# Slot counts for the layer-1 norm statistics tiles in the fused graph-attention and graph-convolution kernel

A Trainium2 kernel in Tile, reviewed for correctness before it was run.

## The reference

~~~python
import numpy as np
import jax
import jax.numpy as jnp
def _softmax(x, axis=-1):
    return jax.nn.softmax(x, axis=axis)
def _gelu(x):
    return jax.nn.gelu(x, approximate=True)
def _silu(x):
    return jax.nn.silu(x)
def _sigmoid(x):
    return jax.nn.sigmoid(x)
def _layernorm(x, axis=-1, eps=1e-5):
    m = jnp.mean(x, axis=axis, keepdims=True)
    v = jnp.var(x, axis=axis, keepdims=True)
    return (x - m) / jnp.sqrt(v + eps)
def _scatter_add(tgt, idx, src, axis=0):
    return tgt.at[idx].add(src)
def _segment_sum(src, seg, n):
    return jax.ops.segment_sum(src, seg, n)
kernel_name = 'mk_adj_resnorm_d2_adj_1024_38a92d'
def setup_inputs(seed: int = 0):
    np.random.seed(seed)
    _w = jnp.asarray
    def _rec_inputs():
        import jax
        import jax.numpy as jnp
        _gk = jax.random.key(seed)
        x = -0.0003929 + 0.9999 * jax.random.normal(jax.random.fold_in(_gk, 1), (32, 512, 1024), jnp.float32)
        _w = (1.0 + jnp.arange(512, dtype=jnp.float32)) ** -0.5
        _w = _w / _w.mean()
        _pij = jnp.clip(0.0625 * _w[:, None] * _w[None, :], 0.0, 1.0)
        _a = jax.random.uniform(jax.random.fold_in(_gk, 2), (512, 512)) < _pij
        _a = jnp.logical_or(_a, jnp.swapaxes(_a, -1, -2))
        _a = jnp.logical_or(_a, jnp.eye(512, dtype=bool))
        _af = _a.astype(jnp.float32)
        _af = _af * jax.random.uniform(jax.random.fold_in(_gk, 3), (512, 512), jnp.float32, 0.05, 0.198159)
        adj = _af
        return x, adj
    x, adj = _rec_inputs()
    def _L0_gnn_setup():
        import jax, jax.numpy as jnp
        import numpy as np
        NEG_SLOPE = 0.01
        key = jax.random.key(seed)
        k1, k2, k3, k4, k5 = jax.random.split(key, 5)
        B, C, N, O = (32, 512, 1024, 512)
        x = jax.random.normal(k1, (B, C, N), dtype=jnp.float32)
        wq = jax.random.normal(k2, (C,), dtype=jnp.float32) * (1.0 / np.sqrt(C))
        wk = jax.random.normal(k3, (C,), dtype=jnp.float32) * (1.0 / np.sqrt(C))
        wm = jax.random.normal(k4, (O, C), dtype=jnp.float32) * (1.0 / np.sqrt(C))
        bm = jax.random.normal(k5, (O,), dtype=jnp.float32) * 0.01
        return {'x': x, 'wq': wq, 'wk': wk, 'wm': wm, 'bm': bm}
    _L0_gnn_all = _L0_gnn_setup()
    _L0_gnn_in = {k: v for k, v in _L0_gnn_all.items() if k in ('wq', 'wk', 'bm', )}
    del _L0_gnn_all
    def _L1_gnn_setup():
        import jax, jax.numpy as jnp
        import numpy as np
        DIM = 199
        K_HOP = 3
        def _khop_support(n, k):
            A = np.eye(n, dtype=np.float64)
            idx = np.arange(n)
            A[idx, (idx + 1) % n] = 1.0
            A[(idx + 1) % n, idx] = 1.0
            S = np.linalg.matrix_power(A, k)
            return (S > 0).astype(np.float32)
        key = jax.random.key(seed)
        kx, kk = jax.random.split(key)
        batch, n, f = (256, DIM, 1024)
        x = jax.random.normal(kx, (batch, n, f), dtype=jnp.float32)
        support = jnp.asarray(_khop_support(n, K_HOP))
        limit = float(np.sqrt(6.0 / (n + n)))
        kernel = jax.random.uniform(kk, (n, n), minval=-limit, maxval=limit, dtype=jnp.float32)
        bias = jnp.zeros((f,), dtype=jnp.float32)
        return {'x': x, 'support': support, 'kernel': kernel, 'bias': bias}
    _L1_gnn_all = _L1_gnn_setup()
    _L1_gnn_in = {k: v for k, v in _L1_gnn_all.items() if k in ('bias', )}
    del _L1_gnn_all
    return {
        "x": x,
        "adj": adj,
        "L0_gnn_wq": _L0_gnn_in["wq"],
        "L0_gnn_wk": _L0_gnn_in["wk"],
        "L0_gnn_bm": _L0_gnn_in["bm"],
        "L1_gnn_bias": _L1_gnn_in["bias"],
    }
def reference(x, adj, L0_gnn_wq, L0_gnn_wk, L0_gnn_bm, L1_gnn_bias):
    import jax
    import jax.numpy as jnp
    def _L0_gnn_ref(x, wq, wk, wm, bm):
        import jax, jax.numpy as jnp
        import numpy as np
        NEG_SLOPE = 0.01
        q = jnp.einsum('c,bcn->bn', wq, x)
        k = jnp.einsum('c,bcn->bn', wk, x)
        scores = q[:, None, :] + k[:, :, None]
        scores = jnp.where(scores > 0, scores, NEG_SLOPE * scores)
        att = jax.nn.softmax(scores, axis=-1)
        agg = jnp.einsum('bcn,bmn->bcm', x, att)
        out = jnp.einsum('oc,bcm->bom', wm, agg) + bm[None, :, None]
        return jax.nn.relu(out)
    def _L1_gnn_ref(x, support, kernel, bias):
        import jax, jax.numpy as jnp
        import numpy as np
        DIM = 199
        K_HOP = 3
        def _khop_support(n, k):
            A = np.eye(n, dtype=np.float64)
            idx = np.arange(n)
            A[idx, (idx + 1) % n] = 1.0
            A[(idx + 1) % n, idx] = 1.0
            S = np.linalg.matrix_power(A, k)
            return (S > 0).astype(np.float32)
        W = support * kernel
        out = jnp.einsum('bnf,nm->bmf', x, W)
        out = out + bias
        return out
    x = _layernorm(x + _L0_gnn_ref(x, L0_gnn_wq, L0_gnn_wk, adj, L0_gnn_bm), axis=-1)
    x = _layernorm(x + _L1_gnn_ref(x, adj, adj, L1_gnn_bias), axis=-1)
    return x
~~~

## The kernel before

This version deadlocked:

~~~text
DeadlockException: Deadlock detected!
Tile oB_0_1042 (needed by I-1043, InstMatmult from kernel.py::550) is waiting for a slot of tag 'B' of pool 'ps' (bufs=1); all of that tag's slots are held by qb_2_993.
If the tiles on a line above must be live at the same time, raise bufs= for their tag or give some of them another tag.
  line 987, in kernel: with _tile.TileContext(nc) as tc:
~~~

~~~python
from contextlib import ExitStack
import concourse.bass as bass
import concourse.tile as tile
from concourse import mybir
from concourse.masks import make_identity
from concourse._compat import with_exitstack
F32 = mybir.dt.float32
BF16 = mybir.dt.bfloat16
I8 = mybir.dt.int8
U32 = mybir.dt.uint32
AF = mybir.ActivationFunctionType
ALU = mybir.AluOpType
AX = mybir.AxisListType
NEG_SLOPE = 0.01
EPS = 1e-5
TINY = 2.0**-126
FAR = -1e30
@with_exitstack
def gat_gcn_resnorm_kernel(
    ctx: ExitStack,
    tc: tile.TileContext,
    x: bass.AP,
    adj: bass.AP,
    wq: bass.AP,
    wk: bass.AP,
    bm: bass.AP,
    bias: bass.AP,
    out: bass.AP,
):
    nc = tc.nc
    P = 128
    B, C, N = x.shape
    CT = C // P
    NT = N // P
    H = 512
    NH = N // H
    CE = C // 2 + 1
    ZW = C + 2
    ZB = ZW + 1
    SC = 32.0
    G = P // 2
    RH = 60
    R = 2 * RH
    NB = N // R + 1
    LAST = N - (NB - 1) * R
    TL = 48
    NS = 2 * ((NB - 1) * RH + TL)
    const = ctx.enter_context(tc.tile_pool(name="const", bufs=1))
    tpool = ctx.enter_context(tc.tile_pool(name="tpool", bufs=2))
    small = ctx.enter_context(tc.tile_pool(name="small", bufs=3))
    single = ctx.enter_context(tc.tile_pool(name="single", bufs=1))
    ps = ctx.enter_context(tc.tile_pool(name="ps", bufs=1, space=bass.MemoryType.PSUM))
    dram = ctx.enter_context(tc.tile_pool(name="dram", bufs=1, space=bass.MemoryType.DRAM))
    ident = const.tile([P, P], F32, name="ident")
    make_identity(nc, ident)
    mhalf = const.tile([P, 1], F32, name="mhalf")
    nc.vector.memset(mhalf, -0.5)
    adj_sb = const.tile([P, CT, C], F32, name="adj_sb")
    nc.sync.dma_start(out=adj_sb, in_=adj.rearrange("(r p) c -> p r c", p=P))
    xall = const.tile([P, 3, CT, N], F32, name="x")
    yall = const.tile([P, CT, N], F32, name="y")
    vall = const.tile([P, CT, N], F32, name="v")
    vec = vall[0 : 3 * CT, CT - 1, 0:P]
    for i, a in enumerate((wq, wk, bm)):
        nc.scalar.dma_start(
            out=vec[i * CT : (i + 1) * CT, :], in_=a.rearrange("(t p) -> t p", p=P)
        )
    nbm = const.tile([P, CT], F32, name="nbm")
    seeds = const.tile([P, 2, H], BF16, name="seeds")
    nc.vector.memset(seeds, 0.0)
    ones = const.tile([P, 1], BF16, name="ones")
    nc.vector.memset(ones, 1.0)
    tri = const.tile([P, 2, G], F32, name="tri")
    nc.vector.memset(tri, 1.0)
    for half in range(2):
        p0 = half * G
        nc.gpsimd.affine_select(
            out=tri[p0 : p0 + G, 0, :], in_=tri[p0 : p0 + G, 0, :], pattern=[[-2, G]],
            compare_op=ALU.is_ge, fill=0.0, base=half * RH, channel_multiplier=1,
        )
        nc.gpsimd.affine_select(
            out=tri[p0 : p0 + G, 1, :], in_=tri[p0 : p0 + G, 1, :], pattern=[[2, G]],
            compare_op=ALU.is_ge, fill=0.0, base=-2 - half * RH, channel_multiplier=-1,
        )
    nc.vector.memset(tri[:, :, 0:1], 1.0)
    for row, i in ((0, 0), (G, 1)):
        nc.vector.memset(tri[row : row + 1, i, :], 1.0)
        nc.vector.memset(tri[row : row + 1, 1 - i, :], 0.0)
    el = const.tile([P, 2], F32, name="el")
    nc.vector.memset(el[:, 0:1], 1.0)
    nc.vector.memset(el[:, 1:2], NEG_SLOPE)
    nc.vector.memset(el[0:1, :], 0.0)
    nc.vector.memset(el[G : G + 1, :], 0.0)
    nel = const.tile([P, 2], F32, name="nel")
    nc.vector.tensor_scalar(nel, el, -1.0, None, ALU.mult)
    first = const.tile([P, 2 * N - P], BF16, name="first")
    nc.vector.memset(first, TINY)
    nc.gpsimd.affine_select(
        out=first, in_=first, pattern=[[-1, 2 * N - P]], compare_op=ALU.is_ge,
        fill=0.0, base=N - P - 1, channel_multiplier=1,
    )
    zrow = const.tile([P, NT, ZW], F32, name="zrow")
    zs = const.tile([P, NB, ZB], F32, name="zs")
    nc.vector.memset(zs, 0.0)
    nc.vector.memset(zs[:, :, 0:1], FAR)
    nc.vector.memset(zs[:, :, C + 1 : ZW], 1.0)
    for row in (0, G):
        nc.vector.memset(zs[row : row + 1, :, C + 1 : ZW], 0.0)
    xs, vs = {}, {}
    for b in range(B):
        xs[b] = xall[:, b % 3]
        vs[b] = vall if b < B - 2 else xall[:, (b - 1) % 3]
    def load(b, ct):
        nc.sync.dma_start(out=xs[b][:, ct, :], in_=x[b, ct * P : (ct + 1) * P, :])
    for b in range(3):
        for ct in range(CT):
            load(b, ct)
        if b == 1:
            nc.sync.dma_start(out=yall[:, 0], in_=bias.partition_broadcast(P))
    tdb = [dram.tile([3 * NS, ZW], F32, name=f"td{i}", tag=f"td{i}") for i in range(2)]
    for td in tdb:
        nc.sync.dma_start(
            out=td.rearrange("(s u) c -> s u c", u=3)[N:NS, 0, :], in_=zs[P + N - NS : P, 0, 0:ZW]
        )
        odd = td.rearrange("(s w u) c -> s w (u c)", w=2, u=3)
        for r in range(0, NS // 2, P):
            n = min(P, NS // 2 - r)
            nc.sync.dma_start(
                out=odd[r : r + n, 1, ZW : 3 * ZW].rearrange("p (j c) -> p j c", j=2),
                in_=zs[0:n, 0:2, 0:ZW],
            )
    wb = const.tile([P, 7, CT // 2, CE], F32, name="wb")
    w1 = adj_sb
    left, right = slice(0, CE), slice(CE, ZW)
    def bank(tag, shape, name):
        return ps.tile(shape, F32, name=name, tag=tag)
    def turn_weights():
        pt = bank("T", [P, N], "pt_v")
        nc.tensor.transpose(pt[:, 0 : 3 * CT], vec, ident[0 : 3 * CT, 0 : 3 * CT])
        for i in range(2):
            nc.vector.tensor_copy(wb[:, 2 * i + 1, :, 0], pt[:, 2 * i : 2 * i + 2])
            nc.vector.tensor_copy(wb[:, 2 * i, :, CE - 1], pt[:, CT + 2 * i : CT + 2 * i + 2])
        nc.vector.tensor_scalar(nbm, pt[:, 2 * CT : 3 * CT], -1.0, None, ALU.mult)
        for ct in (2, 3, 0, 1):
            pt = bank("ABCT"[ct], [P, C], f"pt_{ct}")
            for ot in range(CT):
                nc.tensor.transpose(
                    pt[:, ot * P : (ot + 1) * P], adj_sb[:, ot, ct * P : (ct + 1) * P], ident
                )
            i = 2 * (ct // 2)
            nc.vector.tensor_copy(wb[:, i, ct % 2, 0 : CE - 1], pt[:, C // 2 : C])
            nc.scalar.copy(wb[:, i + 1, ct % 2, 1:CE], pt[:, 0 : C // 2])
        for to, of, less in ((4, 1, 0), (5, 3, 4), (6, 2, 5), (1, 3, 1)):
            nc.vector.tensor_tensor(wb[:, to], wb[:, of], wb[:, less], ALU.subtract)
    def seed_bias():
        part = yall[:, 1, 0:H].bitcast(BF16)
        b0 = yall[:, 0]
        nc.vector.tensor_tensor(b0[:, H:N], b0[:, H:N], b0[:, 0:H], ALU.subtract)
        for i, row in enumerate((0, 32, 64)):
            nc.vector.tensor_copy(part, b0)
            nc.vector.tensor_copy(
                seeds[row : row + 1].rearrange("p h c -> p (h c)"), part[row : row + 1]
            )
            if i < 2:
                nc.vector.tensor_tensor(b0, b0, part, ALU.subtract)
    lo, hi = slice(0, H), slice(H, N)
    C2 = C // 2
    ws = const.tile([P, 3, CT // 2, C2], F32, name="ws")
    a11, a12 = w1[:, 0 : CT // 2, 0:C2], w1[:, CT // 2 : CT, 0:C2]
    a21, a22 = w1[:, 0 : CT // 2, C2:C], w1[:, CT // 2 : CT, C2:C]
    def square_weights():
        nc.vector.scalar_tensor_tensor(w1, adj_sb, SC, adj_sb, ALU.mult, ALU.mult)
        for ct in range(CT):
            w = w1[:, ct, ct * P : (ct + 1) * P]
            nc.vector.scalar_tensor_tensor(w, ident, SC, w, ALU.mult, ALU.add)
        nc.vector.tensor_tensor(ws[:, 0], a21, a22, ALU.add)
        nc.vector.tensor_tensor(ws[:, 1], ws[:, 0], a11, ALU.subtract)
        nc.vector.tensor_tensor(ws[:, 2], a12, ws[:, 1], ALU.subtract)
        nc.vector.tensor_tensor(a21, a11, a21, ALU.subtract)
    quarters = {
        "A11": a11, "A12": a12, "A22": a22,
        "S1": ws[:, 0], "S2": ws[:, 1], "S3": a21, "S4": ws[:, 2],
    }
    lq = const.tile([P, 2 * NB * G], F32, name="lq")
    lw = lq.rearrange("p (k g) -> p k g", g=G)
    rows = const.tile([P, NT, 3 * ZW], F32, name="rows")
    info = {}
    ranks = {}
    due = {}
    us = {}
    ops = {}
    zps = {}
    tabs = {}
    tds = {}
    mixes = {}
    bws = {}
    qbs = {}
    junks = {}
    tops = {}
    halves = {
        "P1": ("A11", 0, "A"), "P2": ("A12", 2, "C"), "P3": ("S4", 3, "B"), "P4": ("A22", 6, "A"),
        "P5": ("S1", 4, "B"), "P6": ("S2", 5, "A"), "P7": ("S3", 1, "A"),
    }
    order = [
        (g, f"P{p}", i)
        for g, p in (
            (0, 2), (0, 1), (0, 5), (0, 6), (0, 3), (0, 7), (1, 2), (0, 4),
            (1, 5), (1, 1), (1, 3), (1, 6), (1, 7), (1, 4),
        )
        for i in range(2)
    ]
    NP = len(order)
    Q = 2 * P
    def side(b, g, name):
        xb = xs[b]
        if name[0] == "A":
            c, n = (int(i) - 1 for i in name[1:])
            n, c = c, n
            return xb[:, 2 * c : 2 * c + 2, n * H + g * Q : n * H + (g + 1) * Q]
        i = int(name[1]) - 1
        if g == 1 and b > 2:
            return rows[:, i, :].rearrange("p (u c) -> p u c", u=3)[:, 0:3:2, 0:Q]
        of = vall if g == 1 else yall
        return of[:, 2:4, i * Q : (i + 1) * Q]
    def mix(b, g, *some, by=nc.vector):
        for i in some:
            of, op, more = {
                1: ("A21", ALU.add, "A22"), 2: ("S1", ALU.subtract, "A11"),
                3: ("A11", ALU.subtract, "A21"), 4: ("A12", ALU.subtract, "S2"),
            }[i]
            by.tensor_tensor(side(b, g, f"S{i}"), side(b, g, of), side(b, g, more), op)
    def project(b, i, j=None):
        for g, name, m in order[i : i + 1 if j is None else j]:
            a, w, at = halves[name]
            first = name in ("P1", "P2", "P5")
            if first and m == 0:
                zps[g, at] = bank(at, [P, 2, H], f"zp_{at}_{b}_{g}")
            for c in range(2):
                nc.tensor.matmul(
                    zps[g, at][:, m, 0:CE],
                    side(b, g, a)[:, c, m * P : (m + 1) * P],
                    wb[:, w, c, :],
                    start=first and c == 0,
                    stop=c == 1,
                    skip_group_check=not first,
                )
    def keep(b, g, *some):
        for what in some:
            at, half, n, seen = {
                "p1": ("A", right, 0, False), "p5": ("B", left, 4, False),
                "u2": ("A", left, 0, False), "11": ("C", right, 0, True),
                "12": ("B", left, 0, True), "22": ("A", left, 4, True), "21": ("A", right, 4, False),
            }[what]
            to = zrow[:, n + 2 * g : n + 2 * g + 2, half]
            of = zps[g, at][:, :, 0:CE]
            if seen:
                nc.vector.tensor_tensor(to, of, to, ALU.add)
            else:
                nc.scalar.copy(to, of)
    def peak(b):
        tops[b] = small.tile([P, 1], F32, name=f"q8_{b}", tag="q8")
        nc.vector.tensor_reduce(tops[b], zrow[:, :, 0], AX.X, ALU.max)
        info[b] = small.tile([P, NT], F32, name=f"kc_{b}", tag="kc")
    def ends(b):
        nc.vector.tensor_copy(info[b][1], zrow[:, :, C + 1])
        nc.vector.memset(zrow[:, :, C + 1], 1.0)
    def spread(b, to="lq"):
        qb = bank("B", [P, N], f"qb_{b}")
        for nt in range(NT):
            nc.tensor.transpose(
                qb[:, nt * P : (nt + 1) * P], zrow[:, nt, 0:1].to_broadcast([P, P]), ident
            )
        mx = bank("C", [P, N], f"mx_{b}")
        nc.tensor.transpose(mx[:, 0:P], tops.pop(b).to_broadcast([P, P]), ident)
        qmax = small.tile([P, 1], F32, name=f"qmax_{b}", tag="qmax")
        bw = small.tile([P, 2], F32, name=f"bw_{b}", tag="bw")
        nc.vector.tensor_reduce(qmax, mx[:, 0:P], AX.X, ALU.max)
        nc.vector.tensor_scalar(bw, nel, qmax, None, ALU.mult)
        if to == "v":
            qs = vall[:, b, :]
            nc.scalar.copy(qs, qb)
            qb = qs
        else:
            qs = lq[:, 0:N]
            nc.scalar.copy(qs, qb)
        td = tdb[b % 2]
        rank = single.tile([P, NT], F32, name=f"rank_{b}", tag="rank")
        ranki = single.tile([P, NT], U32, name=f"ranki_{b}", tag="ranki")
        sgn = single.tile([P, NT], F32, name=f"sgn_{b}", tag="sgn")
        ranks[b] = (rank, ranki)
        tds[b] = td
        bws[b] = bw
        info[b] = (qs, info[b], sgn, qmax)
        qbs[b] = qb
        junk = yall[:, 1] if b < 2 else tpool.tile([P, ZW], F32, name=f"junk_{b}", tag="ts")
        junks[b] = junk.bitcast(I8)
    def place(b, *some, turned=None):
        rank, ranki = ranks[b]
        qs = qbs[b]
        for nt in some:
            o = N - P - nt * P
            lt = junks[b][:, 0:N]
            nc.vector.scalar_tensor_tensor(
                lt, qs, zrow[:, nt, 0:1], first[:, o : o + N],
                ALU.subtract, ALU.is_lt, accum_out=rank[:, nt : nt + 1],
            )
        if turned is None:
            turned = some
        if not turned:
            return
        n0, n1 = turned[0], turned[-1] + 1
        nc.vector.tensor_scalar(ranki[:, n0:n1], rank[:, n0:n1], 3.0, None, ALU.mult)
    def send(b, nt):
        td, ranki = tds[b], ranks[b][1]
        sc = nc.gpsimd.indirect_dma_start(
            out=td[:, :],
            out_offset=bass.IndirectOffsetOnAxis(ap=ranki[:, nt : nt + 1], axis=0),
            in_=zrow[:, nt, :],
            in_offset=None,
            bounds_check=3 * N - 3,
            oob_is_err=False,
        )
        tc.declare_no_dep(sc.ins, group=f"sc_{b}", reason="ranks are distinct")
        tc.add_to_no_dep_group(f"sc_{b}", sc.ins)
    def count(b, nt):
        qs, kc, sgn, qmax = info[b]
        sg = junks[b][:, N : 2 * N]
        nc.scalar.activation(
            sg, qs, AF.Sign, bias=kc[:, nt : nt + 1], accum_out=sgn[:, nt : nt + 1]
        )
    def share(b):
        qs, kc, sgn, qmax = info[b]
        half = single.tile([P, NT], U32, name=f"half_{b}", tag="half")
        nc.vector.tensor_scalar(half, sgn, -0.25, 0.25 * N - 0.25, ALU.mult, ALU.add)
        idx = single.tile([P, NT], U32, name=f"idx_{b}", tag="idx")
        nc.vector.tensor_scalar(idx, half, 2.0, None, ALU.mult)
        t = single.tile([P, 2, NT], F32, name=f"tk_{b}", tag="tk")
        nc.vector.tensor_scalar(t[:, 0, :], kc, qmax, 0.0, ALU.add, ALU.min)
        nc.vector.tensor_scalar(t[:, 1, :], kc, qmax, 0.0, ALU.add, ALU.max)
        tl = single.tile([P, NT], F32, name=f"tl_{b}", tag="tl")
        nc.vector.scalar_tensor_tensor(tl, t[:, 0, :], NEG_SLOPE, t[:, 1, :], ALU.mult, ALU.add)
        ac = single.tile([P, NT, 3], F32, name=f"ac_{b}", tag="ac")
        nc.scalar.activation(ac[:, :, 1], t[:, 0, :], AF.Exp, scale=1.0 - NEG_SLOPE)
        nc.scalar.activation(ac[:, :, 2], t[:, 1, :], AF.Exp, scale=NEG_SLOPE - 1.0)
        info[b] = (idx, ac, kc, tl)
    def fetch(b):
        zd = tds[b].rearrange("(s u) c -> s u c", u=3)
        full = zd[0 : (NB - 1) * R, 0, :].rearrange("(j q p) c -> q p j c", q=2, p=RH)
        for half in range(2):
            r = (NB - 1) * R + half * RH
            n = min(RH, N - r)
            nc.sync.dma_start(
                out=zs[half * G + 1 : half * G + 1 + n, NB - 1, 0:ZW], in_=zd[r : r + n, 0, :]
            )
        for j0, j1 in ((0, 2), (NB - 2, NB - 1), (2, NB - 2)):
            for half in range(2):
                nc.sync.dma_start(
                    out=zs[half * G + 1 : half * G + 1 + RH, j0:j1, 0:ZW],
                    in_=full[half, :, j0:j1, :],
                )
    def weigh(b, part, by=nc.vector):
        bw = bws[b]
        if part == 0:
            w = single.tile([P, 2, NB], F32, name=f"w_{b}", tag="w")
            tabs[b] = w
        w = tabs[b]
        some = ((NB - 2, NB), (0, 2)) if part == 0 else ((0, NB - 2), (2, NB))
        for i, (j0, j1) in enumerate(some):
            nc.scalar.activation(
                w[:, i, j0:j1], zs[:, j0:j1, 0], AF.Exp,
                bias=bw[:, i : i + 1], scale=el[:, i : i + 1],
            )
        for i, (j0, j1) in enumerate(some):
            if part == 1:
                j0, j1 = max(j0, 1), min(j1, NB - 1)
            k = j0 - 1 if i == 0 else NB - 1 + j0
            by.tensor_tensor(
                lw[:, k : k + j1 - j0],
                tri[:, i, :].unsqueeze(1).to_broadcast([P, j1 - j0, G]),
                w[:, i, j0:j1].unsqueeze(2).to_broadcast([P, j1 - j0, G]),
                ALU.mult,
            )
        if part == 1:
            ends = w.rearrange("p i j -> p (i j)")[:, 0 : 2 * NB : 2 * NB - 1]
            nc.vector.tensor_tensor(
                lw[:, 2 * NB - 2 :], tri, ends.unsqueeze(2).to_broadcast([P, 2, G]), ALU.mult
            )
    def table(b, step, by=nc.gpsimd, on=None):
        td = tds[b].rearrange("(s w u) c -> s w u c", w=2, u=3)
        tp = bank("T", [P, 2, H], f"tp_{b}_{step}")
        js = (NB - 1 - step, step)
        ks = (js[0] - 1 if js[0] else 2 * NB - 2, 2 * NB - 1 if js[1] == NB - 1 else NB - 1 + js[1])
        for h in range(2):
            for i, j in enumerate(js):
                nc.tensor.matmul(
                    tp[i * G : (i + 1) * G, h, 0:CE], lw[:, ks[i], :],
                    zs[:, j, 1 + h * CE : 1 + (h + 1) * CE], start=True, stop=True,
                )
        if step < NB // 2:
            ts = tpool.tile([P, ZW], F32, name=f"ts_{b}_{step}", tag="ts")
        else:
            ts = zs[:, NB - 1 - step if step < NB - 1 else NB // 2 + 1, 1:ZB]
        nc.scalar.copy(ts.rearrange("p (h c) -> p h c", h=2), tp[:, :, 0:CE])
        for i, j in enumerate(js):
            to = j - 1 + 2 * i
            if 0 <= to < NB and i == 0:
                by.tensor_copy(zs[0:1, to, 1:ZW], ts[0:1, 0 : ZW - 1])
            elif 0 <= to < NB and on is not None:
                on.tensor_copy(zs[G : G + 1, to, 1:ZW], ts[G : G + 1, 0 : ZW - 1])
            elif 0 <= to < NB:
                nc.scalar.copy(zs[G : G + 1, to, 1:ZW], ts[G : G + 1, 0 : ZW - 1])
        for i, j in enumerate(js):
            n = RH if j < NB - 1 else TL
            nc.sync.dma_start(
                out=td[j * RH : j * RH + n, 0, 1 + i, 1:ZW],
                in_=ts[i * G + 1 : i * G + 1 + n, 0 : ZW - 1],
            )
    def pick(b, mt):
        idx = info[b][0]
        nc.gpsimd.indirect_dma_start(
            out=rows[:, mt, :],
            out_offset=None,
            in_=tds[b].rearrange("(s u) c -> s (u c)", u=3),
            in_offset=bass.IndirectOffsetOnAxis(ap=idx[:, mt : mt + 1], axis=0),
            bounds_check=N,
            oob_is_err=False,
        )
    def own(b, k0=0, k1=NT):
        idx, ac, kc, tl = info[b]
        if k0 == 0:
            g = rows.rearrange("p k (u c) -> p k u c", u=3)
            ra = single.tile([P, NT, 3], F32, name=f"ra_{b}", tag="ra")
            mixes[b] = (g, ra)
        g, ra = mixes[b]
        n, ks = k1 - k0, slice(k0, k1)
        t = single.tile([P, NT], F32, name=f"s_{b}_{k0}", tag="s")[:, 0:n]
        nc.vector.tensor_tensor(t, g[:, ks, 0, 0], kc[:, ks], ALU.add)
        nc.vector.scalar_tensor_tensor(t, t, NEG_SLOPE, t, ALU.mult, ALU.max)
        nc.vector.tensor_tensor(t, t, tl[:, ks], ALU.subtract)
        nc.scalar.activation(ac[:, ks, 0], t, AF.Exp)
    def norm(b, k0=0, k1=NT):
        idx, ac, kc, tl = info[b]
        g, ra = mixes[b]
        n, ks = k1 - k0, slice(k0, k1)
        den = single.tile([P, NT], F32, name=f"den_{b}_{k0}", tag="den")[:, 0:n]
        nc.vector.tensor_tensor(ra[:, ks], g[:, ks, :, C + 1], ac[:, ks], ALU.mult)
        nc.vector.tensor_reduce(den, ra[:, ks], AX.X, ALU.add)
        nc.vector.reciprocal(den, den)
        nc.vector.tensor_tensor(
            ra[:, ks], ac[:, ks], den.unsqueeze(2).to_broadcast([P, n, 3]), ALU.mult
        )
    def shares(b, k0=0, k1=NT):
        own(b, k0, k1)
        norm(b, k0, k1)
    def scale(b, some):
        g, ra = mixes[b]
        for k in some:
            u = g[:, k, 1, 1 : C + 1]
            nc.scalar.activation(u, u, AF.Copy, scale=ra[:, k, 1:2])
    def gain(b, some):
        g, ra = mixes[b]
        for i in (2, 0):
            for k in some:
                u = g[:, k, 1, 1 : C + 1]
                nc.vector.scalar_tensor_tensor(
                    u, g[:, k, i, 1 : C + 1], ra[:, k, i : i + 1], u, ALU.mult, ALU.add
                )
        for k in some:
            us.setdefault(b, []).append(g[:, k, 1, 1 : C + 1])
    def stats(key, t):
        who = "_".join(str(i) for i in key)
        st = small.tile([P, NH, 6], F32, name=f"st_{who}", tag="st")
        for h in range(NH):
            nc.vector.bn_stats(st[:, h, :], t[:, h * H : (h + 1) * H])
        mv = small.tile([P, 2], F32, name=f"mv_{who}", tag="mv")
        nc.vector.bn_aggr(mv, st)
        due[key] = [t, mv]
    def root(*key):
        mv = due[key][1]
        rs = small.tile([P, 1], F32, name="rs_" + "_".join(str(i) for i in key), tag="rs")
        nc.gpsimd.tensor_scalar(rs, mv[:, 1:2], EPS, None, ALU.add)
        nc.gpsimd.tensor_tensor(rs, rs, mhalf, ALU.pow)
        due[key].append(rs)
    def shift(*key):
        t, mv, rs = due[key]
        nb = small.tile([P, 1], F32, name="nb_" + "_".join(str(i) for i in key), tag="nb")
        nc.vector.scalar_tensor_tensor(nb, mv[:, 0:1], -1.0, rs, ALU.mult, ALU.mult)
        due[key].append(nb)
    def apply(*key, by=None):
        t, mv, rs, nb = due.pop(key)
        if by is None:
            nc.scalar.activation(t, t, AF.Identity, bias=nb, scale=rs)
        else:
            by.tensor_scalar(t, t, rs, nb, ALU.mult, ALU.add)
    def turn(b, ot, at="C"):
        ub = us[b]
        op = bank(at, [P, N], f"op_{b}_{ot}")
        for mt in range(NT):
            nc.tensor.transpose(
                op[:, mt * P : (mt + 1) * P], ub[mt][:, ot * P : (ot + 1) * P], ident
            )
        tops[b, ot] = op
    def add(b, ot):
        sm = small.tile([P, 1], F32, name=f"sm_{b}_{ot}", tag="sm")
        nc.vector.scalar_tensor_tensor(
            yall[:, ot], tops.pop((b, ot)), nbm[:, ot : ot + 1], xs[b][:, ot], ALU.max, ALU.add,
            accum_out=sm,
        )
        due[0, b, ot] = sm
    def settle(b, ot):
        sm = due[0, b, ot]
        nm, sq, r = (
            small.tile([P, 1], F32, name=f"{i}_{b}_{ot}", tag=i) for i in ("nm", "sq", "r")
        )
        nc.scalar.activation(nm, sm, AF.Copy, scale=-1.0 / N)
        nc.scalar.activation(xs[b][:, ot], yall[:, ot], AF.Square, bias=nm, accum_out=sq)
        nc.gpsimd.tensor_scalar(r, sq, N * EPS, None, ALU.add)
        nc.gpsimd.tensor_tensor(r, r, mhalf, ALU.pow)
        due[0, b, ot] = nm, r
    def finish(b, ot):
        nm, r = due.pop((0, b, ot))
        nb = small.tile([P, 1], F32, name=f"nb_{b}_{ot}", tag="nb0")
        nc.scalar.activation(nb, nm, AF.Copy, scale=r)
        nc.scalar.activation(yall[:, ot], yall[:, ot], AF.Identity, bias=nb, scale=r)
    y1, y2 = yall[:, 0 : CT // 2], yall[:, CT // 2 : CT]
    parts = {
        "Y11": y1[:, :, lo], "Y12": y1[:, :, hi], "Y21": y2[:, :, lo], "Y22": y2[:, :, hi],
        "T3": y1[:, :, hi], "T4": y1[:, :, lo],
    }
    def part(b, name):
        if name in parts:
            return parts[name]
        i = int(name[1]) - 1
        if b < B - 2:
            u = rows[:, 5 + i, :].rearrange("p (u c) -> p u c", u=3)
            return u[:, 0:3:2, 0:H]
        return vall[:, i, :].rearrange("p (a f) -> p a f", f=H)
    def sums(b, *some):
        for name in some:
            of, less = {
                "T1": ("Y12", "Y11"), "T2": ("Y22", "T1"), "T3": ("Y22", "Y12"), "T4": ("Y21", "T2"),
            }[name]
            nc.vector.tensor_tensor(part(b, name), part(b, of), part(b, less), ALU.subtract)
    def layer1(b):
        v = vs[b]
        row = {"u": slice(0, CT // 2), "v": slice(CT // 2, CT)}
        def seed(at):
            o = ops[b, at] = bank(at, [P, 2, H], f"o{at}_{b}")
            for m in range(2):
                nc.tensor.matmul(o[:, m, :], ones.to_broadcast([P, P]), seeds[:, "AB".index(at), :], start=True, stop=True)
        def make(w, y, at, m, some=range(CT // 2)):
            first = at == "C"
            if first and m == 0:
                ops[b, at] = bank(at, [P, 2, H], f"o{at}_{b}")
            for a in some:
                nc.tensor.matmul(
                    ops[b, at][:, m, :], quarters[w][:, a, m * P : (m + 1) * P],
                    part(b, y)[:, a, :], start=first and a == 0, stop=a == CT // 2 - 1,
                    skip_group_check=not first,
                )
        def read(at, of, half, seen, m=None):
            to, o = v[:, row[of], half], ops[b, at]
            if m is not None:
                to, o = to[:, m, :], o[:, m, :]
            if seen:
                nc.vector.tensor_tensor(to, o, to, ALU.add)
            else:
                nc.scalar.copy(to, o)
        mul = []
        for of in (
            ("A11", "Y11", "A"), ("S1", "T1", "B"), ("S2", "T2", "A"), ("A12", "Y21", "C"),
            ("S3", "T3", "A"), ("S4", "Y22", "B"), ("A22", "T4", "A"),
        ):
            for m in range(2):
                mul.append(lambda *some, of=(*of, m): make(*of, *some))
        what = {
            "p1": ("A", "u", lo, False), "p5": ("B", "v", hi, False), "u2": ("A", "u", hi, False),
            "12": ("B", "u", hi, True), "22": ("A", "v", hi, True), "11": ("C", "u", lo, True),
            "21": ("A", "v", lo, False),
        }
        return seed, mul, lambda name, m=None: read(*what[name], m)
    def stats1(b, *some):
        for mt in some:
            stats((1, b, mt), vs[b][:, mt])
    def roots(b, *some):
        for mt in some:
            root(1, b, mt)
    def ready(b, *some):
        for mt in some:
            shift(1, b, mt)
        for mt in some:
            apply(1, b, mt)
            store(b, mt)
    def store(b, mt):
        nc.sync.dma_start(out=out[b, mt * P : (mt + 1) * P, :], in_=vs[b][:, mt])
    names = ("p1", "p5", "u2", "11", "22", "12", "21")
    def rest(b, after):
        seed, mul, read = layer1(b)
        seed("A")
        for i in range(len(mul)):
            if i == 2:
                seed("B")
            mul[i]()
            if i == 0:
                finish(b, CT - 1)
                sums(b, "T2")
            if b == B - 1 and i > 5:
                read(names[i // 2], i % 2)
            elif i % 2:
                read(names[i // 2])
            if i == 2:
                sums(b, "T3")
            if i == 3:
                sums(b, "T4")
            after(i)
    def last(b):
        parted = {}
        def half(mt, h):
            if mt not in parted:
                parted[mt] = small.tile([P, NH, 6], F32, name=f"st_1_{b}_{mt}", tag="st")
            nc.vector.bn_stats(parted[mt][:, h, :], vs[b][:, mt, h * H : (h + 1) * H])
        def whole(mt):
            half(mt, 0)
            mv = small.tile([P, 2], F32, name=f"mv_1_{b}_{mt}", tag="mv")
            nc.vector.bn_aggr(mv, parted[mt])
            due[1, b, mt] = [vs[b][:, mt], mv]
            root(1, b, mt)
        def done(mt):
            shift(1, b, mt)
            t, mv, rs, nb = due.pop((1, b, mt))
            nc.scalar.activation(t[:, lo], t[:, lo], AF.Identity, bias=nb, scale=rs)
            nc.vector.tensor_scalar(t[:, hi], t[:, hi], rs, nb, ALU.mult, ALU.add)
            for some in (lo, hi):
                nc.sync.dma_start(out=out[b, mt * P : (mt + 1) * P, some], in_=t[:, some])
        def after(i):
            if i in (5, 7):
                ready(b - 1, i - 5, i - 4)
            if i in (3, 5):
                stats1(b - 1, i - 3, i - 2)
                roots(b - 1, i - 3, i - 2)
            if i in (8, 9):
                half(i - 6, 1)
            if i in (10, 11):
                stats1(b, i - 10)
                roots(b, i - 10)
            if i in (12, 13):
                whole(i - 10)
            if i == 12:
                ready(b, 0, 1)
        rest(b, after)
        done(2)
        done(3)
    def phase(s, mid, new, old):
        seed, mul, read = layer1(s)
        more = new + 1 < B
        def rank(*some):
            for nt in some:
                place(new, nt, turned=(nt - 1, nt) if nt % 2 else ())
                if nt == 0:
                    ends(new)
                count(new, nt)
        finish(s, CT - 1)
        seed("A")
        table(mid, NB - 1)
        mul[0]()
        mul[1]()
        pick(mid, 0)
        pick(mid, 1)
        rank(0)
        read("p1")
        seed("B")
        mul[2]()
        mul[3]()
        rank(1)
        send(new, 0)
        send(new, 1)
        pick(mid, 2)
        pick(mid, 3)
        sums(s, "T2")
        rank(2)
        read("p5")
        mul[4]()
        mul[5]()
        rank(3)
        send(new, 2)
        send(new, 3)
        if new < B - 1:
            pick(mid, 4)
        sums(s, "T4")
        read("u2")
        mul[6]()
        mul[7]()
        rank(4)
        sums(s, "T3")
        rank(5)
        send(new, 4)
        send(new, 5)
        if new < B - 1:
            pick(mid, 5)
        read("11")
        mul[8]()
        mul[9]()
        rank(6)
        rank(7)
        send(new, 6)
        send(new, 7)
        if new < B - 1:
            pick(mid, 6)
            pick(mid, 7)
        fetch(new)
        if more:
            mix(new + 1, 0, 1, 2)
        read("22")
        mul[10]()
        mul[11]()
        shares(mid, 0, NT // 2)
        scale(mid, range(NT // 2))
        read("12")
        mul[12]()
        mul[13]()
        if more:
            mix(new + 1, 0, 4, 3)
        gain(mid, (0, 1))
        read("21")
        gain(mid, (2, 3))
    kept = {
        3: (0, "p1", "11"), 5: (0, "p5"), 7: (0, "u2"), 9: (0, "12"), 11: (0, "22"), 15: (0, "21"),
        17: (1, "p5"), 19: (1, "p1", "11"), 21: (1, "12"), 23: (1, "u2"), 25: (1, "22"), 27: (1, "21"),
    }
    kept[21], kept[23] = (), (1, "u2", "12")
    def whole(b, before={}, after={}):
        mix(b, 0, 1, 2, 4, 3)
        mix(b, 1, 1, 2, 4, 3)
        for i in range(NP):
            for f in before.get(i, ()):
                f()
            project(b, i)
            if kept.get(i):
                keep(b, *kept[i])
            for f in after.get(i, ()):
                f()
    def begin():
        turn_weights()
        whole(0)
        square_weights()
        peak(0)
        spread(0, "v")
        ends(0)
        for some in ((0,), (1, 2), (3, 4), (5, 6), (7,)):
            place(0, *some)
            for nt in some:
                send(0, nt)
        fetch(0)
        seed_bias()
        whole(
            1,
            before={
                21: (lambda: weigh(0, 0),),
                24: (lambda: table(0, 0),),
                26: (lambda: table(0, 1), lambda: weigh(0, 1)),
            },
            after={
                i: (lambda z=z: count(0, z),) for z, i in enumerate((3, 7, 10, 14, 17, 21))
            },
        )
        peak(1)
        spread(1, "v")
        ends(1)
        def pair(nt):
            place(1, nt, nt + 1)
            send(1, nt)
            send(1, nt + 1)
        def gather():
            for mt in range(NT // 2):
                pick(0, mt)
            fetch(1)
            for mt in range(NT // 2, NT):
                pick(0, mt)
        whole(
            2,
            before={
                0: (lambda: pair(0), lambda: table(0, 2), lambda: count(0, 6)),
                2: (lambda: pair(4), lambda: table(0, 3), lambda: count(0, 7)),
                4: (lambda: pair(2), lambda: table(0, 4), lambda: share(0)),
                5: (lambda: pair(6), lambda: table(0, 5)),
                7: (lambda: table(0, 6),),
                9: (lambda: table(0, 7),),
                11: (lambda: table(0, 8),),
                12: (gather,),
                13: (lambda: count(1, 0), lambda: count(1, 1)),
                16: (lambda: count(1, 2), lambda: count(1, 3)),
                19: (lambda: count(1, 4), lambda: count(1, 5)),
                23: (lambda: count(1, 6), lambda: count(1, 7), lambda: weigh(1, 0)),
                25: (lambda: table(1, 0),),
                27: (lambda: table(1, 1),),
            },
        )
    def opening():
        shares(0, 0, NT // 2)
        scale(0, range(NT // 2))
        weigh(1, 1)
        gain(0, (0, 1))
        table(1, 2)
        gain(0, (2, 3))
        table(1, 3)
        peak(2)
        shares(0, NT // 2, NT)
        scale(0, range(NT // 2, NT))
        gain(0, range(NT // 2, NT))
        share(1)
        for ot in range(CT):
            turn(0, ot, "CA"[ot % 2])
            table(1, 4 + ot)
            add(0, ot)
            settle(0, ot)
            if ot > 0:
                finish(0, ot - 1)
            if ot == CT - 1:
                sums(0, "T1")
            load(3, ot)
        spread(2)
        phase(0, 1, 2, None)
    def slot(s):
        new, mid, old = s + 2, s + 1, s - 1
        def step(i, j=None):
            for i in range(i, i + 1 if j is None else j):
                project(new, i)
                if kept.get(i):
                    keep(new, *kept[i])
        step(0, 2)
        stats1(old, 0)
        step(2, 4)
        shares(s, NT // 2, NT)
        scale(s, (4, 5))
        step(4, 6)
        stats1(old, 1)
        roots(old, 0, 1)
        scale(s, (6, 7))
        mix(new, 1, 1, 2)
        step(6, 8)
        gain(s, (4, 5))
        step(8, 10)
        mix(new, 1, 4, 3)
        gain(s, (6, 7))
        step(10, 12)
        stats1(old, 2)
        weigh(mid, 0)
        step(12, 16)
        stats1(old, 3)
        roots(old, 2, 3)
        weigh(mid, 1)
        step(16, 18)
        table(mid, 0)
        step(18, 20)
        for mt in (0, 1):
            shift(1, old, mt)
            apply(1, old, mt, by=nc.vector)
            store(old, mt)
        table(mid, 1)
        step(20, 22)
        table(mid, 2)
        share(mid)
        step(22, 24)
        table(mid, 3)
        for mt in (2, 3):
            shift(1, old, mt)
            apply(1, old, mt, by=nc.vector)
            store(old, mt)
        turn(s, 0)
        add(s, 0)
        settle(s, 0)
        step(24)
        table(mid, 4)
        turn(s, 1)
        add(s, 1)
        settle(s, 1)
        finish(s, 0)
        step(25)
        table(mid, 5)
        turn(s, 2)
        add(s, 2)
        settle(s, 2)
        finish(s, 1)
        step(26)
        table(mid, 6)
        peak(new)
        step(27)
        turn(s, 3)
        add(s, 3)
        settle(s, 3)
        finish(s, 2)
        sums(s, "T1")
        table(mid, 7)
        if new + 1 < B:
            for ot in range(CT):
                load(new + 1, ot)
        spread(new)
        phase(s, mid, new, old)
    def end():
        s, mid, old = B - 2, B - 1, B - 3
        weigh(mid, 0, by=nc.gpsimd)
        for mt in range(NT // 2, NT):
            pick(s, mt)
        stats1(old, 0, 1)
        table(mid, 0, by=nc.vector)
        roots(old, 0, 1)
        table(mid, 1, by=nc.vector)
        weigh(mid, 1)
        table(mid, 2, by=nc.vector)
        stats1(old, 2)
        ready(old, 0)
        table(mid, 3, by=nc.vector)
        roots(old, 2)
        stats1(old, 3)
        ready(old, 1)
        table(mid, 4, by=nc.vector)
        roots(old, 3)
        ready(old, 2)
        shares(s, NT // 2, NT)
        scale(s, (4, 5))
        table(mid, 5)
        ready(old, 3)
        share(mid)
        gain(s, (4, 5))
        scale(s, (6, 7))
        table(mid, 6)
        gain(s, (6, 7))
        table(mid, 7)
        turn(s, 0, "A")
        turn(s, 1, "B")
        table(mid, NB - 1)
        turn(s, 2, "C")
        turn(s, 3, "A")
        some = {1: (0, 1), 2: (2, 3, 4), 3: (5, 6, 7)}
        for ot in range(CT):
            add(s, ot)
            settle(s, ot)
            if ot > 0:
                finish(s, ot - 1)
            if ot == CT - 1:
                sums(s, "T1")
            for mt in some.get(ot, ()):
                pick(mid, mt)
        def after(i):
            if i in (3, 9):
                k = (i - 3) * 2 // 3
                shares(mid, k, k + NT // 2)
                scale(mid, range(k, k + NT // 2))
            if i in (5, 7):
                gain(mid, (i - 5, i - 4))
            if i == 9:
                gain(mid, range(NT // 2, NT))
        rest(s, after)
        for ot in range(CT):
            turn(mid, ot, "TCBA"[ot])
        for ot in range(CT):
            add(mid, ot)
            settle(mid, ot)
            if ot > 0:
                finish(mid, ot - 1)
            if ot == CT - 1:
                sums(mid, "T1")
        last(mid)
    with tc.manual_schedule():
        begin()
        opening()
        for s in range(1, B - 2):
            slot(s)
        end()
_INS = ["x", "adj", "L0_gnn_wq", "L0_gnn_wk", "L0_gnn_bm", "L1_gnn_bias"]
_OUTS = [((32, 512, 1024), "float32")]
def kernel(**inputs):
    import numpy as _np
    import concourse.bacc as _bacc
    import concourse.tile as _tile
    from concourse import mybir as _mybir
    from concourse.bass_utils import run_bass_kernel_spmd as _run
    nc = _bacc.Bacc("TRN2", target_bir_lowering=False, num_devices=1)
    arrays, args = {}, []
    for name in _INS:
        a = _np.ascontiguousarray(inputs[name])
        arrays[f"in_{name}_dram"] = a
        args.append(nc.dram_tensor(f"in_{name}_dram", a.shape, _mybir.dt.from_np(a.dtype), kind="ExternalInput").ap())
    for i, (shape, dtype) in enumerate(_OUTS):
        dt = _mybir.dt.from_np(_np.dtype(dtype))
        args.append(nc.dram_tensor(f"out_{i}_dram", shape, dt, kind="ExternalOutput").ap())
    with _tile.TileContext(nc) as tc:
        gat_gcn_resnorm_kernel(tc, *args)
    r = _run(nc, [arrays], core_ids=[0])
    got = tuple(r.results[0][f"out_{i}_dram"] for i in range(len(_OUTS)))
    return got[0]
~~~

## The change

The kernel fuses two graph layers, each with a residual add and a layer norm. It runs a hand-ordered software pipeline over 32 batches and uses four two-bank PSUM tags. This version gives the mean/variance tiles (`mv`) and the reciprocal-root tiles (`rs`) four slots each instead of three. All four row blocks of a batch can then hold their statistics until `shift` and `apply` consume them in a later part of the slot.

~~~diff
--- before.py
+++ after.py
@@ -471,14 +471,14 @@
         who = "_".join(str(i) for i in key)
         st = small.tile([P, NH, 6], F32, name=f"st_{who}", tag="st")
         for h in range(NH):
             nc.vector.bn_stats(st[:, h, :], t[:, h * H : (h + 1) * H])
-        mv = small.tile([P, 2], F32, name=f"mv_{who}", tag="mv")
+        mv = small.tile([P, 2], F32, name=f"mv_{who}", tag="mv", bufs=4)
         nc.vector.bn_aggr(mv, st)
         due[key] = [t, mv]
     def root(*key):
         mv = due[key][1]
-        rs = small.tile([P, 1], F32, name="rs_" + "_".join(str(i) for i in key), tag="rs")
+        rs = small.tile([P, 1], F32, name="rs_" + "_".join(str(i) for i in key), tag="rs", bufs=4)
         nc.gpsimd.tensor_scalar(rs, mv[:, 1:2], EPS, None, ALU.add)
         nc.gpsimd.tensor_tensor(rs, rs, mhalf, ALU.pow)
         due[key].append(rs)
     def shift(*key):
~~~

## The check

The check is the build for the chip, then a run in the instruction-level simulator with its race detector on. The run must end, and the outputs must be finite and agree with the reference within bounds. The ways it can end:

A. it passes
B. a data race: two accesses to the same memory (SBUF, PSUM or DRAM) that nothing orders, a PSUM bank conflict among them
C. a semaphore race: a wait that different increments can meet, or an increment or clear that is not ordered with a wait and can change what the wait sees
D. deadlock or hang: instructions wait on each other for ever, whether the build finds the cycle, the simulator stops, or the run times out
E. NaN or inf turns up in an output or on the way
F. wrong values: finite, but they differ from the reference by more than the check allows
G. a read of memory that was never written or still holds another tile's data, or an access out of bounds
H. the build refuses the kernel: no space, an operand or instruction that the hardware rules do not allow, or a check of the builder such as low-precision accumulation
I. the chip stops the program with an error

## The review, before the run

**What the edit touches.** In `slot`, `stats1(old, 0)` to `stats1(old, 3)` and both `roots` calls come before the first `shift(1, old, mt)`. Four `mv` and four `rs` tiles are therefore live together. With `bufs=3`, the fourth `bn_aggr` would wait for a release by `shift`, which stands later on the same Vector queue. Four slots close that hole. `ready` and `end` need no more than four.

**SBUF space.** Rounding each tile up to 32 bytes gives these sizes per partition:
- `const` is about 206,688 bytes.
- `ts` is 4,160 bytes.
- `small` is 1,344 + 64 bytes.
- `single` is about 608 bytes.

The sum is about 212,864 bytes against about 208 KiB. It is tight.

**Tag consistency.** `whole` inside `last` still asks for `tag="mv"` without `bufs=4`. If the pool insists on one count per tag, the build would refuse this while tracing. More likely the tag keeps its count or takes the larger one.

**PSUM slots, the place of least trust.** Tags A, B, C and T hold one slot of two banks each, which is all eight banks. The earlier failure named `oB_0` waiting for tag B while `qb_2` holds it, at the matmul in `seed`. Tracing that tile in the new code:
- `spread(2)` takes the default `to="lq"`. It runs `qb = bank("B", ...)`, then `qs = lq[:, 0:N]` and `nc.scalar.copy(qs, qb)`. Unlike the `"v"` branch, it does not rebind `qb`.
- `qbs[b] = qb` therefore stores the PSUM tile, and `place` reads it through `qs = qbs[b]`. Only `count` uses the SBUF copy.
- The last reader of `qb_2` is thus `place(2, 7)`, called by `rank(7)` in `phase(0, 1, 2, None)`.
- `phase` calls `seed("B")` after `rank(0)`. Its first write needs the only slot of B while seven `place` calls are still to come.

**Can Vector drain those calls while TensorE waits?** Under `tc.manual_schedule()` the written order holds. Vector can run `place` 0 to 5 with `sums` T2, T4 and T3, whose inputs do not need the B bank. It then reaches `read("11")`, a `tensor_tensor` on `oC`. That needs `mul[6]` and `mul[7]`, which sit on TensorE behind `seed("B")`. `rank(6)` and `rank(7)` come after `read("11")`.

The cycle is: `seed("B")` waits for `place(2, 7)`, which waits behind `read("11")`, which waits for `mul[7]`, which waits behind `seed("B")`. Scalar is caught as well, since `read("p5")` needs `mul[3]`.

**Does the edit reach this cycle?** No. The first `mv` or `rs` tile is created by `stats1(old, 0)` in `slot(1)`, after `phase(0, ...)`. Layer 0 uses `sm`, `nm`, `sq` and `r`. The `small` pool is also separate from `ps`. Every later `slot` repeats the same B conflict through `spread(new)` and `phase`.

**Other places checked.**
- `lq[:, 0:N]` beside `table(mid, NB - 1)`: that step reads `lw` entries 16 and 17, columns 1024 to 1151, so it does not overlap the copy.
- `seed("A")` after `turn(0, 3, "A")`: `add(0, 3)` has read that tile earlier in the order, so A is freed.
- T3 and T4 overwrite Y12 and Y11. Y12 is no matmul operand, and Y11 is consumed by `mul[0]` and `mul[1]` before T4 is written.
- Mixed accumulation over the banks, the scatter indices and the numerics are unchanged and lie behind the build failure.

Chances: A 2%, B 1%, C 0.5%, D 91%, E 0.5%, F 0.5%, G 0.5%, H 3.5%, I 0.5%.

Forecast: D

## The result

The version was refused by the build.

~~~text
AssertionError: In a pool, same tags must have the same bufs, align_bytes and offset, but bufs 3 != 4 or align_bytes 32 != 32 or offset None != None for mv
  line 650, in last: rest(b, after)
  line 615, in rest: after(i)
  line 647, in after: whole(i - 10)
  line 624, in whole: mv = small.tile([P, 2], F32, name=f"mv_1_{b}_{mt}", tag="mv")
~~~

## The repair

A later version passed the same check. Against the failing version:

~~~diff
--- before.py
+++ after.py
@@ -126,6 +126,10 @@
         for r in range(0, NS // 2, P):
             n = min(P, NS // 2 - r)
             nc.sync.dma_start(
+                out=odd[r : r + n, 0, ZW : 3 * ZW].rearrange("p (j c) -> p j c", j=2)[:, :, 0:1],
+                in_=zs[0:n, 0:2, 1:2],
+            )
+            nc.sync.dma_start(
                 out=odd[r : r + n, 1, ZW : 3 * ZW].rearrange("p (j c) -> p j c", j=2),
                 in_=zs[0:n, 0:2, 0:ZW],
             )
@@ -265,7 +269,7 @@
         nc.vector.tensor_copy(info[b][1], zrow[:, :, C + 1])
         nc.vector.memset(zrow[:, :, C + 1], 1.0)
     def spread(b, to="lq"):
-        qb = bank("B", [P, N], f"qb_{b}")
+        qb = bank("B" if to == "v" else "T", [P, N], f"qb_{b}")
         for nt in range(NT):
             nc.tensor.transpose(
                 qb[:, nt * P : (nt + 1) * P], zrow[:, nt, 0:1].to_broadcast([P, P]), ident
@@ -385,9 +389,9 @@
             nc.vector.tensor_tensor(
                 lw[:, 2 * NB - 2 :], tri, ends.unsqueeze(2).to_broadcast([P, 2, G]), ALU.mult
             )
-    def table(b, step, by=nc.gpsimd, on=None):
+    def table(b, step, by=nc.gpsimd, on=None, at="T"):
         td = tds[b].rearrange("(s w u) c -> s w u c", w=2, u=3)
-        tp = bank("T", [P, 2, H], f"tp_{b}_{step}")
+        tp = bank(at, [P, 2, H], f"tp_{b}_{step}")
         js = (NB - 1 - step, step)
         ks = (js[0] - 1 if js[0] else 2 * NB - 2, 2 * NB - 1 if js[1] == NB - 1 else NB - 1 + js[1])
         for h in range(2):
@@ -501,7 +505,7 @@
             )
         tops[b, ot] = op
     def add(b, ot):
-        sm = small.tile([P, 1], F32, name=f"sm_{b}_{ot}", tag="sm")
+        sm = small.tile([P, 1], F32, name=f"sm_{b}_{ot}", tag="sm", bufs=2)
         nc.vector.scalar_tensor_tensor(
             yall[:, ot], tops.pop((b, ot)), nbm[:, ot : ot + 1], xs[b][:, ot], ALU.max, ALU.add,
             accum_out=sm,
@@ -519,7 +523,7 @@
         due[0, b, ot] = nm, r
     def finish(b, ot):
         nm, r = due.pop((0, b, ot))
-        nb = small.tile([P, 1], F32, name=f"nb_{b}_{ot}", tag="nb0")
+        nb = small.tile([P, 1], F32, name=f"nb_{b}_{ot}", tag="nb0", bufs=2)
         nc.scalar.activation(nb, nm, AF.Copy, scale=r)
         nc.scalar.activation(yall[:, ot], yall[:, ot], AF.Identity, bias=nb, scale=r)
     y1, y2 = yall[:, 0 : CT // 2], yall[:, CT // 2 : CT]
@@ -621,7 +625,7 @@
             nc.vector.bn_stats(parted[mt][:, h, :], vs[b][:, mt, h * H : (h + 1) * H])
         def whole(mt):
             half(mt, 0)
-            mv = small.tile([P, 2], F32, name=f"mv_1_{b}_{mt}", tag="mv")
+            mv = small.tile([P, 2], F32, name=f"mv_1_{b}_{mt}", tag="mv", bufs=4)
             nc.vector.bn_aggr(mv, parted[mt])
             due[1, b, mt] = [vs[b][:, mt], mv]
             root(1, b, mt)
@@ -661,7 +665,7 @@
                 count(new, nt)
         finish(s, CT - 1)
         seed("A")
-        table(mid, NB - 1)
+        table(mid, NB - 1, at="C")
         mul[0]()
         mul[1]()
         pick(mid, 0)
~~~

## Which parts matter

Each of these was run through the same check:

- the repair without its part at lines 504 to 504 (from `sm = small.tile([P, 1], F32, name=f"sm_{b}_{ot}", tag="sm")`) of the failing version: passed the check
- the repair without its part at lines 522 to 522 (from `nb = small.tile([P, 1], F32, name=f"nb_{b}_{ot}", tag="nb0")`) of the failing version: passed the check
- the repair without its part at lines 128 to 128 (from `nc.sync.dma_start(`) of the failing version: produced NaN or inf ("NonfiniteError: td0_133 has 256 nan elements, 0.12970168612191957% of the runs that the gather moves")
- the repair without its part at lines 268 to 268 (from `qb = bank("B", [P, N], f"qb_{b}")`) of the failing version: deadlocked ("DeadlockException: Deadlock detected! / Tile oB_0_1052 (needed by I-1053, InstMatmult from kernel.py::554) is waiting for a slot of tag 'B' of pool 'ps' (bufs=1); all of that tag's slots are held by qb_2_1003. / If the tiles on a line above must be live at the same time, raise bufs= for their tag or give some of them another tag.")
- only the part of the repair at lines 128 to 128 (from `nc.sync.dma_start(`) of the failing version: was refused by the build, as before
- only the part of the repair at lines 268 to 268 (from `qb = bank("B", [P, N], f"qb_{b}")`) of the failing version: was refused by the build, as before

## Why

**The fault.** The pool `small` is opened with `bufs=3`. The tag `mv` is requested at two places in the code, and the change edited only one of them:

- in `stats`: `mv = small.tile([P, 2], F32, name=f"mv_{who}", tag="mv", bufs=4)`
- in `whole` inside `last`: `mv = small.tile([P, 2], F32, name=f"mv_1_{b}_{mt}", tag="mv")`, which falls back to the pool's 3.

The builder requires one count per tag in a pool. The message gives both numbers: "bufs 3 != 4 ... for mv". Its other two terms agree (32 and 32, None and None), so the count is the only conflict. The tag `rs` also went to 4, but it is requested only in `root`, so it has nothing to disagree with.

**When it fires.** The first `mv` request is in `slot(1)`, through `stats1(old, 0)`, with 4. Every later request through `stats` also says 4. In `last(mid)` the calls at `i` 3, 5, 10 and 11 go through `stats`. At `i` = 12, `if i in (12, 13): whole(i - 10)` calls `whole(2)`. Its `half(2, 0)` succeeds, and then the `mv` request meets a tag fixed at 4. The call chain in the message is `last`, `rest`, `after`, `whole`.

**Why not the deadlock first.** The earlier deadlock was reported at `with _tile.TileContext(nc) as tc:`, around the whole traced body. The assertion is raised inside a `tile()` call in that body, so slots were never scheduled.

**What cures it.** The repair's `bufs=4` on the request in `whole` makes both requests agree. This is a cure: the tag has one slot set of four. No run shows that line alone or the repair without it. The two single-part runs, at 128 and at 268, lacked it and were refused as before.

**What the other parts do.** Those at 268 and at 128 cure faults that the assertion hid.

- Line 268, `bank("B" if to == "v" else "T", ...)`. Without it the build deadlocks: `oB_0_1052` waits for tag B, held by `qb_2_1003`. In code order the holder comes first, in `spread(2)` at the end of `opening`. The waiter is `seed("B")` in `phase`, after `rank(0)`. The last reader of `qb_2` is `place` in `rank(7)`, later still. It stands behind `read("11")` on Vector, which needs `mul[6]` and `mul[7]`, behind `seed("B")` on TensorE. Tile numbers are 10 above the original report: the part at 128 adds five transfers for each of two `td` buffers.
- `table(mid, NB - 1, at="C")` goes with that move. With `qb` in T until `rank(7)`, a table step in T early in `phase` would meet the same hold. Not run.
- Line 128 writes column 0 of slots `u` = 1 and 2 on even rows. `table` writes only `1:ZW` there, and `idx` is `half` times 2, so every gathered row is even. One gather moves 128 × 3 × 514 = 197,376 elements, and 128 × 2 = 256 of them were never written: 0.1297%, the figure reported.
- `bufs=2` on `sm` and `bufs=2` on `nb0`: the check passes with either one left out. Leaving out both at once is not run.

**Not settled.** By the order in `slot`, four `mv` tiles are live before the first `shift`, so three slots should block on Vector. No run keeps 3 at both places with the rest repaired.

## On a chip

Nothing reaches a chip: the builder stops while the kernel is being traced, so no program exists. The disagreement is only in the slot bookkeeping, and the harm is the refusal itself. This rests on the tool message and the code.

## The review in hindsight

The review found the cause and chose another letter. It wrote that `whole` inside `last` "still asks for `tag="mv"` without `bufs=4`" and that a strict pool "would refuse this while tracing". The step that went wrong is "More likely the tag keeps its count or takes the larger one", which was assumed without support. All requests of one tag share one slot set, so two counts are contradictory, and the kernel before the change never gives a tag two counts, so it offers no precedent for tolerance. The code does not print the pool's rule, but the contradiction was visible. It also comes before any slot scheduling, so H deserved far more than 3.5%.

The deadlock analysis was right about what lay behind: the run of the repair without its part at 268 stops on `oB_0` against `qb_2`, the waiter and holder of the cycle the review traced through `read("11")`. It was correct as a later failure, not as the first. The line "the scatter indices and the numerics are unchanged" is true of the edit, but it left unexamined column 0 of slots `u` = 1 and 2 on the even rows of `td`, which the run without the part at 128 exposes as NaN.

## What to carry to other kernels

When a change gives a tag its own `bufs`, search for every other request of that tag in the same pool, including special-case copies for the last trip. This builder refuses a tag whose requests disagree on the count. When several faults are suspected, order them by stage: an assertion in a `tile()` call ends the build before a slot deadlock can be reported. A refusal can also hide later faults; here a PSUM deadlock and a gather of unwritten DRAM both stood behind it.
